# A change to a kernel

A Trainium2 kernel in raw Bass. Each change is traced through the code before it is run; then its result is given, and at the end why.

## The inputs

From the reference program:

~~~python
kernel_name = 'mk_conv_seq_d1_conv_nhwc192_r4_ff4c45'
~~~

The reference program's inputs, by name, type and shape:

~~~text
x: float32 [16, 56, 56, 48]
L0_conv_norm1_g: float32 [48]
L0_conv_norm1_b: float32 [48]
L0_conv_qkv_w: float32 [48, 144]
L0_conv_qkv_b: float32 [144]
L0_conv_rpb_table: float32 [169, 6]
L0_conv_proj_w: float32 [48, 48]
L0_conv_proj_b: float32 [48]
L0_conv_norm2_g: float32 [48]
L0_conv_norm2_b: float32 [48]
L0_conv_fc1_w: float32 [48, 192]
L0_conv_fc1_b: float32 [192]
L0_conv_fc2_w: float32 [192, 48]
L0_conv_fc2_b: float32 [48]
~~~

## The kernel

This version passes the check below. Parts that the changes do not touch are left out, as marked.

~~~python
import numpy as np
import concourse.bass as bass
from concourse import mybir
from contextlib import ExitStack
B, H, W, C = 16, 56, 56, 48
WS, SS, NH = 7, 3, 6
N = WS * WS
HD = C // NH
HID = 4 * C
NWX = W // WS
EPS = 1e-5
UW = 16
UNITS = B * (H // WS) * NWX // UW
EDGE = UNITS - UNITS // (H // WS)
TOK = UW * N
CH = 7
PT = TOK // CH
HALF = TOK // 2
PAIRS = UW // 2
G, HP = 2, 3
GP = 64
AP_ = GP + N
FULL = 128
KQ = 32
KD = HP * HD
MROW = KQ + KD
HEADS = HP * G
LOW = HD * HEADS
ROWS = LOW + HD * HEADS
TROW = ROWS
HL = 2 * C + 1
COLS = HP * N
CP = HD + 1
# ... lines 34 to 42 left out
WV = 2 * FULL
WF1 = WV + C
WF1B = WF1 + FULL
WP = WF1B + 2 * FULL
WCOLS = WP + C
HTOK = 4 * PT
GW = HTOK + FULL - PT
WPS = WCOLS
YW = C + 1
EARLY = 7
LATE = UNITS - 5
DEEP = 4
# ... lines 55 to 60 stand in the diff
          (slice(KROWS + 19, KROWS + 20), 0, slice(LOW, LOW + 1)))
def exists(u):
    return not isinstance(u, int) or 0 <= u < UNITS
def done(u):
    return min(max(u + 1, 0), UNITS) if isinstance(u, int) else u + 1
def wait(engine, semaphore, value):
    if not (isinstance(value, int) and value <= 0):
        engine.wait_ge(semaphore, value)
# ... lines 69 to 72 left out
def swin_block_kernel(nc, x, weights, gains, shifts, w2, b2, rpb, headrow_d, grow_d, maskt, ident, onescol, out):
    f32, f16, bf16 = mybir.dt.float32, mybir.dt.float16, mybir.dt.bfloat16
    ALU, ACT, AX = mybir.AluOpType, mybir.ActivationFunctionType, mybir.AxisListType
    ctx = ExitStack()
    with ctx:
        def sb(name, shape, dt, within=ctx):
            return within.enter_context(nc.sbuf_tensor(name, shape, dt))
        def sem(name):
            return ctx.enter_context(nc.semaphore(name))
        xres_all = sb("xres", [AP_, UNITS, CH * C], f32)
        xres = xres_all[0:PT, :, :]
        nmean = sb("nmean", [PT, UNITS, CH], f32)
        nmean2 = sb("nmean2", [PT, UNITS, CH], f32)
        sqsum2 = sb("sqsum2", [PT, UNITS, CH], f32)
        rstd2 = sb("rstd2", [PT, UNITS, CH], f32)
        early, middle, last = slice(0, EARLY), slice(EARLY, LATE), slice(LATE, UNITS)
        xc = [sb(f"xc{i}", [PT, CH, C], f32) for i in range(2)]
        sq = sb("sq", [PT, CH, C], f32)
        ssum = sb("ssum", [PT, CH], f32)
        sqsum = sb("sqsum", [PT, CH], f32)
        var = sb("var", [PT, CH], f32)
        rstd = sb("rstd", [PT, CH], f32)
# ... lines 95 to 103 stand in the diff
        wh = sb("wh", [HL, WCOLS + 1], f16)
        wl = sb("wl", [HL, WCOLS + 1], f16)
        w2h = sb("w2h", [128, 3, C], f16)
        w2l = sb("w2l", [128, 3, C], f16)
        b2t = sb("b2t", [PT, C], f32)
        b2r = sb("b2r", [1, 2, CH, C], f16)
        ones = sb("ones", [1, FULL], f16)
        idt = sb("idt", [FULL, FULL], f16)
# ... lines 112 to 114 left out
        psT = aux.bitcast(f16)
        psM = banks[2].bitcast(f16)[:, 6 * FULL:6 * FULL + AP_]
        s_x = [sem(f"x_loaded{i}") for i in range(2)]
        s_const = sem("weights_loaded")
        s_tabs = sem("tables_loaded")
        s_prep = sem("weights_prepared")
# ... lines 121 to 139 left out
        s_klow = sem("k_low_ready")
# ... lines 141 to 148 left out
        s_sb = sem("score_operands_ready")
        s_tb = [sem(f"tscore_operands_ready{i}") for i in range(2)]
        s_qg = sem("q_blocks_ready")
        s_kg = [sem(f"k_blocks_of_group{g}_ready") for g in range(G)]
        s_kz = sem("k_groups_cleared")
# ... lines 154 to 161 stand in the diff
        s_s = sem("scores_full")
        s_max = sem("rowmax_ready")
        s_m16 = sem("m16_ready")
        s_mtp = sem("m_transposed")
        s_mT = sem("mT_ready")
# ... lines 167 to 190 left out
        s_hT = [sem(f"mlp_x_transposed{i}") for i in range(DEEP)]
# ... lines 192 to 197 left out
        NCONST, NTABS, NZERO = 16 * 5, 16 * 6, 16 * 6
# ... lines 199 to 211 left out
        def mlp_centre(pool, u, par):
            wait(pool, s_mxn, done(u - 2))
            nc.gpsimd.tensor_tensor(xc[par][:, :, :], x_of(u), spread(of_unit(nmean2, u)), ALU.add).then_inc(s_mxc, 1)
        def mlp_scale(pool, u, par):
            pool.wait_ge(s_mxc, done(u))
            wait(pool, s_mlo, done(u - 2))
# ... lines 218 to 232 left out
        def spread(column):
            return column.unsqueeze(2).to_broadcast([PT, CH, C])
        def ln_sum(dve, u, n):
            wait(dve, s_mean, n - 1)
# ... lines 237 to 240 left out
        def ln_centre(pool, u, par, n):
            wait(pool, s_xn, n - 2)
# ... lines 243 to 245 left out
        def ln_square(act, par, n):
            wait(act, s_sqsum, n - 1)
            act.wait_ge(s_xc, n)
            nc.scalar.activation(sq[:, :, :], xc[par][:, :, :], ACT.Square).then_inc(s_sq, 1)
        def ln_sum_squares(dve, n):
            dve.wait_ge(s_sq, n)
            wait(dve, s_var, n - 1)
# ... lines 253 to 257 left out
        def ln_rsqrt(pool, n):
            wait(pool, s_xn, n - 1)
            pool.wait_ge(s_var, n)
            nc.gpsimd.tensor_tensor(rstd[:, :], var[:, :], mhalf[:, :], ALU.pow).then_inc(s_pow, 1)
        def ln_scale(pool, par, n):
            wait(pool, s_xlo, n - 1)
            pool.wait_ge(s_pow, n + 1)
            nc.gpsimd.tensor_tensor(xn[:, :, :], xc[par][:, :, :], rstd[:, :].unsqueeze(2).to_broadcast([PT, CH, C]),
                                    ALU.mult).then_inc(s_xn, 1)
        def ln_high(act, n):
            act.wait_ge(s_xn, n)
            wait(act, s_xtp, n - 1)
# ... lines 270 to 274 left out
        def x_transposes(pe, n):
            pe.wait_ge(s_xlo, n)
            for c in range(CH):
                i = nc.tensor.transpose(psT[:, c * PT:(c + 1) * PT], xtok[:, c, :], idt[0:PT, 0:PT])
            i.then_inc(s_xtp, 1)
        actx = ExitStack()
        ctx.enter_context(actx)
        def sba(name, shape, dt):
# ... lines 283 to 292 stand in the diff
        bs_h = sba("bs_h", [AP_, 4, COLS], f16)
        bt_h = sba("bt_h", [AP_, 4, COLS], f16)
        bt_l = sba("bt_l", [AP_, 4, COLS], f16)
# ... lines 296 to 302 stand in the diff
        QAB = [sba(f"QAB{i}", [FULL, 2, UW, N], f16) for i in range(2)]
        KA = [sba(f"KA{i}", [FULL, UW, N], f16) for i in range(2)]
        KM = sba("KM", [FULL, UW, N], f16)
        QAg = [sba(f"QAg{i}", [FULL, UW, G, GP], f16) for i in range(2)]
        KAh = [sba(f"KAh{i}", [FULL, HP, UW, N], f16) for i in range(2)]
        KAg = [sba(f"KAg{i}", [FULL, UW, G, GP], f16) for i in range(2)]
        Qh = [sba(f"Qh{i}", [FULL, 2, HP, UW, N], f16) for i in range(2)]
        Vn = [sba(f"Vn{i}", [FULL, 2, G, PAIRS * HP, CP], f16) for i in range(2)]
        Vb = [sba(f"Vb{i}", [FULL, 2, 2, G, PAIRS * HP * CP], f16) for i in range(2)]
        rowmax = sba("rowmax", [AP_, UW, HP], f32)
        m16 = sba("m16", [AP_, FULL], f16)
        mT = sba("mT", [HP * UW, AP_], f16)
        p32 = [sba(f"p32_{i}", [AP_, HP, 2, GP], f32) for i in range(4)]
        pl = [sba(f"pl{i}", [AP_, HP, 2, GP], f16) for i in range(4)]
        rsum = sba("rsum", [AP_, 2, 4 * HP, G], f32)
        on = sba("on", [AP_, PAIRS, C], f32)
        otok = sba("otok", [AP_, PAIRS, FULL], f16)
        OT = sba("OT", [HL, TOK + FULL - PT], f16)
        xc2 = sba("xc2", [PT, CH, C], f32)
        sq2 = sba("sq2", [PT, CH, C], f32)
        def p_high(p):
            return p32[p % 4][:, :, :, :].bitcast(bf16)[:, :, :, 1::2]
        def attention_phase(e, step, weights, tables):
            step(-3, 1, False)
            step(-2, 0, False)
            if weights:
                weights()
            if tables:
                tables()
            for t in range(-1, 5):
                step(t, t % 2, False)
            with e.Fori(5, EDGE - 2, 2) as i:
                step(i, 1, False)
                step(i + 1, 0, False)
            for t in range(EDGE - 1, EDGE + 2):
                step(t, t % 2, False)
            with e.Fori(EDGE + 2, UNITS - 5, 2) as i:
                step(i, 0, True)
                step(i + 1, 1, True)
            for t in range(UNITS - 4, UNITS + 5):
                step(t, t % 2, True)
        def wrapped(u, late):
            return u >= EDGE if isinstance(u, int) else late
        block = actx.enter_context(nc.Block())
        @block.sync
        def _(sp):
            def load(u, par):
                wait(sp, s_x[par], 8 * (u - par))
                sp.dma_start(xres[:, bass.ds(u, 1), :], x[bass.ds(u, 1), :, :].rearrange("u p n -> p u n")).then_inc(s_x[par], 16)
            load(0, 0)
            sp.dma_start(w32[0:2 * C], weights[0:2 * C]).then_inc(s_const, 16)
            sp.dma_start(w32[2 * C:HL], weights[2 * C:HL]).then_inc(s_const, 16)
            load(1, 1)
            for dst, src in ((rpb32[0:PT], rpb[0:PT]), (rpb32[PT:AP_], rpb[PT:AP_]), (mask32[0:PT], maskt[0:PT]),
                             (mask32[PT:AP_], maskt[PT:AP_]), (w2f[:], w2), (b2t[:], b2)):
                sp.dma_start(dst, src).then_inc(s_tabs, 16)
            def clear_blocks():
                sp.wait_ge(s_vz, 1)
                zeros = KAh[1][:, :, :, :].rearrange("p a w n -> p (a w n)")
                for k in Qh:
                    for level in range(2):
                        sp.dma_start(k[:, level, :, :, :].rearrange("p a w n -> p (a w n)"), zeros).then_inc(s_zero, 16)
                for k in Vb:
                    flat = k[:, :, :, :, :].rearrange("p l w g n -> p (l w g n)")
                    sp.dma_start(flat, zeros[:, 0:8 * PAIRS * HP * CP]).then_inc(s_zero, 16)
# ... lines 368 to 387 stand in the diff
                             KAg[par][0:LOW, :, :, :].rearrange("p w g n -> p (w g n)")).then_inc(s_kb[par], 16)
            def step(t, par, late):
                new = 1 - par
                if isinstance(t, int) and t == 0:
                    sp.wait_ge(s_zero, NZERO)
                    sp.wait_ge(s_expanded, 1)
# ... lines 394 to 400 stand in the diff
                        sp.dma_start(Qh[new][TROW + g:TROW + g + 1, 1, :, :, :].rearrange("o a w n -> o (a w) n"),
                                     mT[:, g * GP:g * GP + N]).then_inc(s_mrow, 16)
                if exists(t + 1):
                    sp.wait_ge(s_klow, 2 * done(t + 1))
                    for hp in range(HP):
                        sp.dma_start(KAh[new][hp:ROWS:HP, hp, :, :], KA[new][hp:ROWS:HP, :, :]).then_inc(s_sb, 16)
                if exists(t):
                    if not exists(t + 1):
                        sp.wait_ge(s_qlow, 2 * done(t))
# ... lines 410 to 421 stand in the diff
                    for w in range(2):
                        for g in range(G):
# ... lines 424 to 440 stand in the diff
                    load(t + 5, new)
                if isinstance(t, int) and t == EDGE + 1:
                    load(t + 6, par)
                if isinstance(t, int) and UNITS + 2 <= t < UNITS + 2 + FRONT:
                    u = t - UNITS - 2
# ... lines 446 to 452 stand in the diff
            pool.wait_ge(s_pow, 1)
            for k in KAh:
                i = nc.gpsimd.memset(k[:, :, :, :], 0.0)
            i.then_inc(s_vz, 1)
            def step(t, par, late):
# ... lines 458 to 464 left out
                    low(t - 2, 3)
                    low(t - 2, 4)
                if exists(t + 2):
                    ln_rsqrt(pool, t + 3)
                if exists(t - 2):
# ... lines 470 to 475 stand in the diff
                if exists(t - 1):
                    low(t - 1, 0)
                if exists(t + 3):
                    ln_centre(pool, t + 3, 1 - par, t + 4)
                if exists(t - 1):
                    low(t - 1, 1)
                    low(t - 1, 2)
                if exists(t - 4):
                    pool.wait_ge(s_xres, done(t - 4))
                    wait(pool, s_sq2, done(t - 5))
                    nc.gpsimd.tensor_tensor(xc2[:, :, :], x_of(t - 4), spread(of_unit(nmean2, t - 4)), ALU.add).then_inc(s_xc2, 1)
                if isinstance(t, int) and t == UNITS + 1:
# ... lines 488 to 493 left out
                if isinstance(t, int) and t == UNITS + 1:
# ... lines 495 to 497 left out
            def prepare_tables():
                chain = [0]
                def link(i):
                    chain[0] += 1
                    i.then_inc(s_tlink, 1)
                    pool.wait_ge(s_tlink, chain[0])
                pool.wait_ge(s_scaled, 1)
                bias = [rpb32[:, k:k + 1, :].to_broadcast([AP_, 4, COLS]) for k in range(2)]
                nc.gpsimd.tensor_tensor(bs_h[:, :, :], mask32[:, :, :], bias[0], ALU.add)
# ... lines 507 to 513 stand in the diff
                act.dma_start(dst[:], src).then_inc(s_const, 16)
            def step(t, par, late):
                new = 1 - par
                def k_high(j):
                    act.wait_ge(s_kfull, 2 * (t + 1) + j + 1)
                    wait(act, s_klow, 2 * t + j + 1)
                    nc.scalar.activation(KM[:, 8 * j:8 * j + 8, :], lin[:, 0:HALF].rearrange("p (w n) -> p w n", n=N),
                                         ACT.Copy, scale=lorow[:, 0:1]).then_inc(s_khigh, 1)
                def q_high(j):
                    src = (aux, lin)[j][:, 0:HALF].rearrange("p (w n) -> p w n", n=N)
                    act.wait_ge(s_qfull, 2 * (t + 1) + j + 1)
                    if j == 0:
                        wait(act, s_qg, done(t - 1))
                        if exists(t - 1):
                            act.wait_ge(s_tb[new], blocks_of(t - 1, new))
                    nc.scalar.activation(QAB[new][:, 0, 8 * j:8 * j + 8, :], src, ACT.Copy,
# ... lines 530 to 537 left out
                def exp(u, p):
                    act.wait_ge(s_st, PAIRS * u + p + 1)
                    wait(act, s_pv, PAIRS * u + p - 3)
                    src = st[p % 2][0:AP_, 0:2 * COLS].rearrange("p (w a n) -> p w a n", w=2, n=N)
                    nc.scalar.activation(p32[p % 4][:, :, :, 0:N].rearrange("p a w n -> p w a n"), src, ACT.Exp,
                                         scale=1.0 / SB).then_inc(s_exp, 1)
                if exists(t - 2):
                    exp(t - 2, 4)
# ... lines 546 to 551 stand in the diff
                    act.wait_ge(s_otp, done(t - 3))
                    nc.scalar.activation(OT[:, 0:TOK].rearrange("p (w n) -> p w n", n=N),
                                         psT[0:HL, :].rearrange("p (w n) -> p w n", n=GP)[:, :, 0:N],
                                         ACT.Copy).then_inc(s_OT, 1)
                if exists(t - 5):
                    act.wait_ge(s_xc2, done(t - 5))
                    wait(act, s_sqsum2, done(t - 6))
# ... lines 559 to 565 left out
                if isinstance(t, int) and t == UNITS + 1:
                    act.wait_ge(s_var2, 1)
                    deviation(slice(0, LATE)).then_inc(s_std2, 1)
                if exists(t):
                    wait(act, s_st, PAIRS * done(t - 2))
                    act.wait_ge(s_klow, 2 * done(t))
                    nc.scalar.activation(KAg[par][0:KROWS, :, 0, 0:N], KA[par][0:KROWS, :, :], ACT.Copy,
                                         scale=grow[0:KROWS, 0:1]).then_inc(s_kg[0], 1)
# ... lines 574 to 579 left out
                if exists(t):
                    nc.scalar.activation(KAg[par][0:KROWS, :, 1, 0:N], KA[par][0:KROWS, :, :], ACT.Copy,
                                         scale=grow[0:KROWS, 1:2]).then_inc(s_kg[1], 1)
# ... lines 583 to 598 left out
                    nc.scalar.activation(otok[:, :, 0:C], on[:, :, :], ACT.Copy).then_inc(s_ohi, 1)
                if exists(t + 1):
                    v_high()
                if exists(t + 3):
                    ln_square(act, new, t + 4)
# ... lines 604 to 615 stand in the diff
            nc.tensor.matmul(banks[0][0:HL, 0:WF1], shift[:, 0, :], w32[0:C, 0:WF1], start=True, stop=True).then_inc(s_prep_p, 1)
            nc.tensor.matmul(banks[6][0:HL, 0:WP - WF1], shift[:, 1, :], w32[0:C, WF1:WP], start=True, stop=True)\
              .then_inc(s_prep_p, 1)
            def step(t, par, late):
                new = 1 - par
# ... lines 621 to 624 left out
                def k_piece(j):
                    if j == 0:
                        pe.wait_ge(s_xT, done(t + 1))
                        wait(pe, s_xres, done(t - 4))
                        if not exists(t - 4):
                            wait(pe, s_qlow, 2 * done(t))
# ... lines 631 to 633 left out
                def q_piece(j):
                    if j == 0:
                        wait(pe, s_OT, done(t - 3))
                        if not exists(t - 3):
                            wait(pe, s_vlow, done(t))
# ... lines 639 to 641 left out
                def v_piece():
# ... lines 643 to 646 left out
                    for p in range(PAIRS):
                        tok = xT[new][:, 2 * p:2 * p + 2, :].rearrange("p w n -> p (w n)")
                        dst = aux[:, 0:PAIRS * C].rearrange("p (g a n) -> p g a n", g=G, n=HP * HD)[:, :, p, :]
                        nc.tensor.matmul(dst, tok, wh[:, WV:WV + C].rearrange("p (g n) -> p g n", g=G), start=True, stop=False)
                        i = nc.tensor.matmul(dst, tok, wl[:, WV:WV + C].rearrange("p (g n) -> p g n", g=G), start=False, stop=True)
                    i.then_inc(s_vfull, 1)
                def out_piece():
                    pe.wait_ge(s_OT, done(t - 3))
                    wait(pe, s_qlow, 2 * done(t + 1))
                    if not exists(t + 1):
                        wait(pe, s_xres, done(t - 4))
                    for c in range(CH):
                        tok = OT[:, c * PT:c * PT + FULL]
                        dst = lin[:, c * YW:(c + 1) * YW]
                        nc.tensor.matmul(dst, tok, wh[:, WP:WP + YW], start=True, stop=False)
                        i = nc.tensor.matmul(dst, tok, wl[:, WP:WP + YW], start=False, stop=True)
                    i.then_inc(s_out, 1)
                def bias_pair(bank, table, in_last_strip, p, start):
                    kind = 2 * in_last_strip
                    if p % 4 == 3:
                        src = table[:, kind:kind + 2, :]
                    else:
                        src = table[:, kind:kind + 1, :].to_broadcast([AP_, 2, COLS])
                    nc.tensor.matmul(bank[:, 0:2 * COLS].rearrange("p (w n) -> p w n", w=2), idt[0:AP_, :], src,
                                     start=start, stop=False, skip_group_check=True)
                def scores(u, upar, p):
                    bank = sc[:, p % 2, :]
                    if p == 0 and isinstance(u, int) and u == 0:
                        pe.wait_ge(s_tables, 1)
                    if p == 0:
                        pe.wait_ge(s_sb, 16 * HP * done(u))
                        pe.wait_ge(s_qg, done(u))
                    if p % 2 == 0:
                        wait(pe, s_max, PAIRS // 2 * u + p // 2)
                    bias_pair(bank, bs_h, wrapped(u, late), p, True)
                    for w in range(2):
                        i = nc.tensor.matmul(bank[:, w * COLS:(w + 1) * COLS],
                                             QAg[upar][:, 2 * p + w, :, :].rearrange("p g n -> p (g n)"),
                                             KAh[upar][:, :, 2 * p + w, :], start=False, stop=True, skip_group_check=True)
                    i.then_inc(s_s, 1)
                def t_scores(u, upar, p):
                    bank = st[p % 2]
                    if p == 0:
                        pe.wait_ge(s_tb[upar], blocks_of(u, upar))
                        for g in range(G):
# ... lines 692 to 699 stand in the diff
                        for level in range(2):
                            i = nc.tensor.matmul(bank[:, w * COLS:(w + 1) * COLS],
                                                 (KAg, KB)[level][upar][:, 2 * p + w, :, :].rearrange("p g n -> p (g n)"),
                                                 Qh[upar][:, level, :, 2 * p + w, :], start=False, stop=True, skip_group_check=True)
                    i.then_inc(s_st, 1)
                def pv(u, upar, p):
                    pe.wait_ge(s_pl, PAIRS * u + p + 1)
                    if p == 0:
                        pe.wait_ge(s_vb[upar], v_blocks_of(u, upar))
                    if p % 4 == 0:
                        wait(pe, s_norm, 2 * (u - 1) + p // 4 + 1)
                    for hp in range(HP):
                        at = (p % 4 * HP + hp) * 2 * G * CP
                        dst = po[p // 4][:, at:at + 2 * G * CP].rearrange("p (w g d) -> p w g d", w=2, g=G)
                        for k, (pr, level) in enumerate(((p_high(p), 0), (p_high(p), 1), (pl[p % 4], 0))):
                            v = Vb[upar][0:AP_, level, :, :, (p * HP + hp) * CP:(p * HP + hp + 1) * CP]
                            i = nc.tensor.matmul(dst, pr[:, hp, :, :].rearrange("p w n -> p (w n)"), v,
                                                 start=(k == 0), stop=(k == 2))
                    i.then_inc(s_pv, 1)
                if isinstance(t, int) and t == 2:
                    pe.wait_ge(s_prep, 2)
                if exists(t - 1):
                    pe.wait_ge(s_m16, done(t - 1))
# ... lines 723 to 728 stand in the diff
                        pe.wait_ge(s_vlow, done(t))
                    else:
                        wait(pe, s_OT, done(t - 4))
# ... lines 732 to 740 stand in the diff
                if exists(t):
                    scores(t, par, 2)
                    scores(t, par, 3)
                if exists(t + 1):
                    k_piece(1)
# ... lines 746 to 748 left out
                if exists(t):
                    scores(t, par, 4)
                    scores(t, par, 5)
# ... lines 752 to 758 left out
                if exists(t):
                    scores(t, par, 6)
                if exists(t + 1):
                    q_piece(1)
                if exists(t):
                    scores(t, par, 7)
# ... lines 765 to 781 left out
                if exists(t - 1):
                    t_scores(t - 1, new, 4)
                    t_scores(t - 1, new, 5)
                    pv(t - 1, new, 1)
                if exists(t + 1):
# ... lines 787 to 792 stand in the diff
        @block.vector
        def _(dve):
            chain = [0]
            def link(i):
                chain[0] += 1
                i.then_inc(s_link, 1)
                dve.wait_ge(s_link, chain[0])
            for k in (*QAg, *KAg):
                i = nc.vector.memset(k[:, :, :, :], 0.0)
            i.then_inc(s_kz, 1)
# ... lines 803 to 807 left out
            def clear_values():
                for k in Vn:
                    link(nc.vector.memset(k[:, :, :, :, HD:CP], 0.0))
                    for w in range(2):
                        nc.vector.memset(k[w * GP:w * GP + N, 0, :, :, HD:CP], SV / SO)
            def clear_outputs():
# ... lines 814 to 817 left out
                for k in pl:
                    nc.vector.memset(k[:, :, :, N:GP], 1.0)
                nc.vector.memset(m16[:, :], 0.0)
                nc.vector.memset(rowmax[:, :, :], 0.0)
                for k in p32:
                    nc.vector.memset(k[:, :, :, N:GP], 1.0)
            def expand_low(strip, part):
                rows = low_rows[strip].rearrange("p a (i w) n -> p a i w n", i=2)
                if part < HP:
                    return nc.vector.tensor_copy(rows[:, part, :, 0:NWX - 1, :],
                                                 bt_l[:, 2 * strip, part * N:(part + 1) * N].unsqueeze(1).unsqueeze(1)
                                                 .to_broadcast([AP_, 2, NWX - 1, N]))
                return nc.vector.tensor_copy(rows[:, :, :, NWX - 1, :],
                                             bt_l[:, 2 * strip + 1, :].rearrange("p (a n) -> p a n", n=N).unsqueeze(2)
                                             .to_broadcast([AP_, HP, 2, N]))
            flat = "p w n -> p (w n)"
            def step(t, par, late):
                new = 1 - par
                def k_low(j):
                    piece = slice(8 * j, 8 * j + 8)
                    dve.wait_ge(s_khigh, 2 * (t + 1) + j + 1)
                    if j == 0:
                        for g in range(G):
                            wait(dve, s_kg[g], done(t - 1))
                        wait(dve, s_sb, 16 * HP * done(t - 1))
# ... lines 843 to 845 left out
                def q_low(j):
                    piece = slice(8 * j, 8 * j + 8)
                    dve.wait_ge(s_qhigh, 2 * (t + 1) + j + 1)
                    nc.vector.scalar_tensor_tensor(QAB[new][0:LOW, 1, piece, :],
                                                   (aux, lin)[j][0:LOW, 0:HALF].rearrange("p (w n) -> p w n", n=N),
                                                   SQ / (SX * SWT), QAB[new][0:LOW, 0, piece, :],
# ... lines 852 to 859 left out
                def block(dst, src, g):
                    return nc.vector.tensor_scalar(dst[:, :, g, 0:N], src, grow[:, g:g + 1], None, ALU.mult)
                def rmax(p):
                    dve.wait_ge(s_s, PAIRS * t + p + 2)
                    if p == 0:
                        wait(dve, s_m16, done(t - 1))
                    nc.vector.tensor_reduce(rowmax[:, 2 * p:2 * p + 4, :].rearrange("p (k w) a -> p k (w a)", k=2),
                                            sc[0:AP_, :, 0:2 * COLS].rearrange("p k (a n) -> p k a n", n=N),
                                            AX.X, ALU.max).then_inc(s_max, 1)
                def invert_sums(b):
                    dve.wait_ge(s_pv, PAIRS * (t - 2) + 4 * b + 4)
                    sums = po[b][0:AP_, 0:4 * HP * 2 * G * CP].rearrange("p (a w g d) -> p a w g d", w=2, g=G, d=CP)[:, :, 0, :, HD]
                    nc.vector.reciprocal(rsum[:, b, :, :], sums).then_inc(s_rsum, 1)
                def normalize(b):
                    dve.wait_ge(s_rsum, 2 * (t - 2) + b + 1)
                    for w in range(2):
                        r = slice(w * GP, w * GP + N)
                        o = po[b][r, 0:4 * HP * 2 * G * CP].rearrange("p (a w g d) -> p a w g d", w=2, g=G, d=CP)[:, :, w, :, :]
                        dst = on[r, 4 * b:4 * b + 4, :].rearrange("p a (h g d) -> p (a h) g d", g=G, d=HD)
                        rs = rsum[r, b, :, :]
                        i = nc.vector.tensor_tensor(dst, o[:, :, :, 0:HD], rs.unsqueeze(3).to_broadcast([N, 4 * HP, G, HD]),
                                                    ALU.mult)
                    i.then_inc(s_norm, 1)
                if isinstance(t, int) and t == UNITS + 1:
                    dve.wait_ge(s_sqsum2, LATE)
                    half_variance(slice(0, LATE)).then_inc(s_var2, 1)
                if exists(t - 1):
                    dve.wait_ge(s_mtp, done(t - 1))
                    wait(dve, s_mrow, 16 * G * done(t - 2))
                    nc.vector.tensor_copy(mT[:, :], psM[0:HP * UW, :]).then_inc(s_mT, 1)
                if exists(t + 2):
                    ln_sum_squares(dve, t + 3)
                if isinstance(t, int) and t == -2:
                    clear_outputs()
                    scale_weights()
                if exists(t):
# ... lines 896 to 906 stand in the diff
                    k_low(1)
                if exists(t - 2):
                    invert_sums(0)
                if exists(t):
                    rmax(4)
# ... lines 912 to 914 left out
                if exists(t - 2):
                    wait(dve, s_olo, done(t - 3))
                    normalize(0)
                if isinstance(t, int) and t == UNITS:
# ... lines 919 to 922 left out
                    b2 = b2t[0:1, :].unsqueeze(1).to_broadcast([1, CH, C])
# ... lines 924 to 927 left out
                if isinstance(t, int) and t == -1:
# ... lines 929 to 934 left out
                if exists(t):
                    rmax(6)
# ... lines 937 to 941 left out
                if exists(t + 1):
                    wait(dve, s_s, PAIRS * done(t - 1))
# ... lines 944 to 947 left out
                if exists(t):
                    dve.wait_ge(s_max, PAIRS // 2 * done(t))
                    nc.vector.tensor_scalar(m16[:, 0:HP * UW].rearrange("p (a w) -> p a w", a=HP),
                                            rowmax[:, :, :].rearrange("p w a -> p a w"), -1.0 / SM, LOGP * SB / SM,
                                            ALU.mult, ALU.add).then_inc(s_m16, 1)
                if exists(t - 3):
                    dve.wait_ge(s_out, done(t - 3))
                    y = lin[0:PT, 0:CH * YW].rearrange("p (c n) -> p c n", n=YW)
# ... lines 956 to 959 left out
                if isinstance(t, int) and t == UNITS + 1:
                    dve.wait_ge(s_std2, 1)
                    link(invert_deviation(early))
                    link(square_times_variance(nc.vector, early, link))
                    refined(early).then_inc(s_rstd2, 1)
                if isinstance(t, int) and UNITS + 2 <= t < UNITS + 2 + FRONT:
                    mlp_low(dve, t - UNITS - 2, t - UNITS - 2)
                if isinstance(t, int) and t == -1:
# ... lines 968 to 970 left out
                if isinstance(t, int) and t == 0:
                    prepare_late_weights()
                if isinstance(t, int) and 0 < t <= HP:
                    expand_low(1, t - 1)
                if isinstance(t, int) and t == HP + 1:
                    expand_low(1, HP).then_inc(s_expanded, 1)
            row = w32[2 * C:HL, :]
            def scale_weights():
                link(nc.vector.memset(wqkv[:, 0:WV], 0.0))
                nc.vector.memset(wqkv[2 * C:HL, WK + TROW:WK + TROW + G], SM / SQ)
                dve.wait_ge(s_const, NCONST)
                link(nc.vector.tensor_reduce(lorow[:, :], idt[:, LOW:ROWS], AX.X, ALU.add))
                nc.vector.tensor_scalar(lorow[:, :], lorow[:, :], SQ / (SX * SWT), None, ALU.mult)
                for g in range(G):
                    nc.vector.tensor_reduce(grow[:, g:g + 1], idt[:, g:FULL:G], AX.X, ALU.add)
                dve.wait_ge(s_prep_p, 2)
                link(nc.vector.tensor_tensor(row[:, 0:WF1], row[:, 0:WF1], banks[0][2 * C:HL, 0:WF1], ALU.add))
                link(nc.vector.tensor_scalar(w32[0:2 * C, 0:WF1], w32[0:2 * C, 0:WF1], gain[:, 0:1], None, ALU.mult))
                link(nc.vector.tensor_scalar(w32[:, WQ:WQ + FULL], w32[:, WQ:WQ + FULL], float(HD ** -0.5), None, ALU.mult))
            def prepare_weights():
                for j in range(HEADS):
                    at = j % G * KQ + j % HP * HD
                    for half in range(2):
                        first = half * LOW + j
                        nc.vector.tensor_copy(wqkv[:, WQ:WV].rearrange("p (a n) -> p a n", a=2)
                                              [:, :, first:first + HEADS * (HD - 1) + 1:HEADS],
                                              w32[:, WQ:WV].rearrange("p (a n) -> p a n", a=2)[:, :, at:at + HD])
# ... lines 998 to 1001 left out
                link(nc.vector.tensor_scalar(wh[:, WQ:WF1], wqkv[:, :], SWT, None, ALU.mult))
                nc.vector.scalar_tensor_tensor(wl[:, WQ:WF1], wqkv[:, :], SWT, wh[:, WQ:WF1],
                                               ALU.mult, ALU.subtract).then_inc(s_prep, 1)
            def prepare_late_weights():
                link(nc.vector.tensor_tensor(row[:, WF1:WP], row[:, WF1:WP], banks[6][2 * C:HL, 0:WP - WF1], ALU.add))
                link(nc.vector.tensor_scalar(w32[0:2 * C, WF1:WP], w32[0:2 * C, WF1:WP], gain[:, 1:2], None, ALU.mult))
                link(nc.vector.tensor_scalar(wh[:, WF1:WCOLS], w32[:, WF1:WCOLS], SWT, None, ALU.mult))
                link(nc.vector.scalar_tensor_tensor(wl[:, WF1:WCOLS], w32[:, WF1:WCOLS], SWT, wh[:, WF1:WCOLS],
# ... lines 1010 to 1016 left out
                link(nc.vector.tensor_scalar(w2h[:, :, :], w2f[:, :, :], SWT, None, ALU.mult))
                nc.vector.scalar_tensor_tensor(w2l[:, :, :].rearrange(f), w2f[:, :, :].rearrange(f), SWT,
                                               w2h[:, :, :].rearrange(f), ALU.mult, ALU.subtract).then_inc(s_prep, 1)
            attention_phase(dve, step, prepare_weights, None)
        actx.close()
        gel = [sb(f"gel{i}", [128, 3, GW], f32) for i in range(2)]
        gl = [sb(f"gl{i}", [128, 3, GW], f16) for i in range(2)]
        ybuf = [sb(f"ybuf{i}", [PT, CH * C], f32) for i in range(2)]
        def fresh(u):
            return exists(u) and not (isinstance(u, int) and u < FRONT)
# ... lines 1027 to 1030 left out
        def hT_landed(u, slot):
            return 16 // DEEP * (u - slot) + 16
# ... lines 1033 to 1042 left out
        def _(sp):
            def step(t, slot):
# ... lines 1045 to 1057 left out
        def _(pool):
            def step(t, slot):
# ... lines 1060 to 1078 left out
        def _(act):
            def step(t, slot):
                par = slot % 2
                def gelu(k):
# ... lines 1083 to 1085 left out
                    if k == 0:
                        wait(act, s_y, t - 1)
# ... lines 1088 to 1104 left out
        def _(pe):
            def step(t, slot):
                par = slot % 2
                if exists(t):
                    pe.wait_ge(s_hT[slot], hT_landed(t, slot))
                    wait(pe, s_g, 3 * (t - 1))
                    for k in range(2):
                        lo, hi = (0, HTOK) if k == 0 else (HTOK, TOK)
                        dst = banks[3 * par + k][:, 0:hi - lo]
                        nc.tensor.matmul(dst, wh[:, WF1:WF1 + FULL], hT_of(slot, lo, hi), start=True, stop=False)
                        nc.tensor.matmul(dst, wl[:, WF1:WF1 + FULL], hT_of(slot, lo, hi), start=False, stop=True).then_inc(s_h, 1)
# ... lines 1116 to 1122 left out
                if exists(t - 1):
# ... lines 1124 to 1126 left out
                    wait(pe, s_yo, t - 2)
# ... lines 1128 to 1132 left out
                    for c in range(CH):
                        k, at = c // 4, (c % 4) * PT
                        dst = banks[7 - par][:, c * C:(c + 1) * C]
# ... lines 1136 to 1143 left out
        def _(dve):
# ... lines 1145 to 1151 left out
            def step(t, slot):
# ... lines 1153 to 1174 left out
                if exists(t - 1):
                    dve.wait_ge(s_y, done(t - 1))
                    wait(dve, s_store[1 - par], 8 * (t - 1 - (1 - par)))
# ... lines 1178 to 1194 left out
    for k, at in enumerate((WQ, WK)):
# ... lines 1196 to 1207 left out
def _position_bias(table):
    i = np.arange(N)
    r, c = i // WS, i % WS
    at = (r[:, None] - r[None, :] + WS - 1) * (2 * WS - 1) + (c[:, None] - c[None, :] + WS - 1)
    out = np.zeros((AP_, 2, HP, N), np.float32)
    for g in range(G):
        for hp in range(HP):
# ... lines 1215 to 1240 left out
        for hp in range(HP):
# ... lines 1242 to 1273 left out
~~~

## The check

Each version is built for the chip and then run in the instruction-level simulator with its race detector on. The run must end, and the outputs must be finite and agree with the reference within bounds. A version can fail by a data race, a semaphore race, a deadlock, NaN or inf, wrong values, a read of memory that it has not written, or a refusal by the build. The simulator fills memory that was never written with NaN and refuses most reads of bytes that still belong to an earlier tile.

## Change 1, to the kernel above

~~~diff
--- before.py
+++ after.py
@@ -55,6 +55,7 @@
 FRONT = 2
 KROWS = TROW + G
 BLR = HP * UW * N
+KB_AT = 2 * (WCOLS + WF1)
 PLACES = ((slice(LOW, ROWS), 1, slice(0, LOW)), (slice(KROWS, FULL), 1, slice(GP, GP + FULL - KROWS)),
           (slice(KROWS, KROWS + 16), 0, slice(GP + FULL - KROWS, GP + FULL - KROWS + 16)),
           (slice(KROWS + 16, KROWS + 19), 0, slice(GP + FULL - KROWS + 16, AP_)),
@@ -95,9 +96,9 @@
         mhalf = sb("mhalf", [PT, CH], f32)
         xn = sb("xn", [PT, CH, C], f32)
         xtok = sb("xtok", [PT, CH, FULL], f16)
-        hT_flat = sb("hT_all", [FULL, 4 * UW * FULL // 2], f16)
+        hT_flat = sb("hT_all", [FULL, KB_AT + UW * FULL], f16)
         hT_all = hT_flat[:, 0:DEEP * CH * PT].rearrange("p (d n) -> p d n", d=DEEP)
-        htok_all = sb("htok_all", [PT + 1, DEEP - 1, CH * FULL], f16)
+        htok_all = sb("htok_all", [FULL, DEEP - 1, CH * FULL], f16)
         hT = [hT_all[:, i, :].rearrange("p (c n) -> p c n", n=PT) for i in range(DEEP)]
         htok = [xtok, *(htok_all[0:PT, i, :].rearrange("p (c n) -> p c n", n=FULL) for i in range(DEEP - 1))]
         mxn = [xn, sq]
@@ -154,8 +155,9 @@
         s_kb = [sem(f"second_k_blocks_ready{i}") for i in range(2)]
         s_expanded = sem("bias_low_expanded")
         s_saved = sem("last_strip_bias_saved")
-        s_rows = sem("bias_low_rows_placed")
-        s_ident = sem("identity_rows_placed")
+        s_rowq = sem("bias_low_rows_in_q_placed")
+        s_rows = [sem(f"bias_low_rows_in_blocks_placed{i}") for i in range(2)]
+        s_ident = [sem(f"identity_rows_placed{i}") for i in range(2)]
         s_vz = sem("k_blocks_cleared")
         s_zero = sem("q_and_v_blocks_cleared")
         s_vb = [sem(f"v_blocks_ready{i}") for i in range(2)]
@@ -283,10 +285,10 @@
             return sb(name, shape, dt, actx)
         room = hT_all[:, :, :].rearrange("p d n -> p (d n)").bitcast(f32)
         w32, wqkv = room[0:HL, 0:WCOLS], room[0:HL, WCOLS:WCOLS + WF1]
-        AT = WCOLS + WF1
-        w2f = room[:, AT:AT + 3 * C].rearrange("p (k n) -> p k n", n=C)
-        rpb32 = room[0:AP_, AT + 3 * C:AT + 3 * C + 2 * COLS].rearrange("p (k n) -> p k n", n=COLS)
-        mask32 = htok_all[:, :, :].rearrange("p d n -> p (d n)").bitcast(f32)[0:AP_, 0:4 * COLS].rearrange("p (k n) -> p k n", n=COLS)
+        tables32 = htok_all[:, :, :].rearrange("p d n -> p (d n)").bitcast(f32)
+        mask32 = tables32[0:AP_, 0:4 * COLS].rearrange("p (k n) -> p k n", n=COLS)
+        rpb32 = tables32[0:AP_, 4 * COLS:6 * COLS].rearrange("p (k n) -> p k n", n=COLS)
+        w2f = tables32[:, 6 * COLS:6 * COLS + 3 * C].rearrange("p (k n) -> p k n", n=C)
         gain = sba("gain", [2 * C, 2], f32)
         shift = sba("shift", [C, 2, HL], f32)
         wpsum = sba("wpsum", [HL, 1], f32)
@@ -296,7 +298,7 @@
         lorow = sba("lorow", [FULL, 1], f32)
         grow = sba("grow", [FULL, G], f32)
         xT = [sba(f"xT{i}", [HL, UW, GP], f16) for i in range(2)]
-        KB = [hT_flat[:, i * UW * FULL:(i + 1) * UW * FULL].rearrange("p (w g n) -> p w g n", g=G, n=GP) for i in range(2)]
+        KB = [hT_flat[:, at:at + UW * FULL].rearrange("p (w g n) -> p w g n", g=G, n=GP) for at in (KB_AT, 0)]
         low_rows = [xres_all[:, UNITS - 8 + 4 * i:UNITS - 4 + 4 * i, :].rearrange("p u c -> p (u c)").bitcast(f16)[:, 0:BLR]
                     .rearrange("p (a w n) -> p a w n", a=HP, n=N) for i in range(2)]
         strip_rows = nc.dram_tensor("strip_rows", (AP_, BLR), f16, kind="Internal").ap()
@@ -368,20 +370,29 @@
             def place_in_q(par, rows):
                 for hp in range(HP):
                     sp.dma_start(QAB[par][LOW + hp:ROWS:HP, 1, :, :].rearrange("p w n -> p (w n)"),
-                                 rows[hp:LOW:HP, hp * UW * N:(hp + 1) * UW * N]).then_inc(s_rows, 16)
+                                 rows[hp:LOW:HP, hp * UW * N:(hp + 1) * UW * N]).then_inc(s_rowq, 16)
             def place_in_blocks(par, rows):
-                for dst, level, src in PLACES:
-                    sp.dma_start(Qh[par][dst, level, :, :, :].rearrange("p a w n -> p (a w n)"), rows[src, :]).then_inc(s_rows, 16)
-            PLACED = 16 * (HP + len(PLACES))
-            def place_identity():
+                for hp, others in ((0, slice(1, 3)), (1, slice(0, 3, 2)), (2, slice(0, 2))):
+                    src = rows[hp:LOW:HP, :].rearrange("p (a m) -> p a m", a=HP)[:, others, :]
+                    sp.dma_start(Qh[par][LOW + hp:ROWS:HP, 1, others, :, :].rearrange("p a w n -> p a (w n)"), src)\
+                      .then_inc(s_rows[par], 16)
+                for dst, level, src in PLACES[1:]:
+                    sp.dma_start(Qh[par][dst, level, :, :, :].rearrange("p a w n -> p (a w n)"), rows[src, :]).then_inc(s_rows[par], 16)
+            def place_identity(par, level):
+                for dst, at, src in PLACES:
+                    if at == level:
+                        n = dst.stop - dst.start
+                        sp.dma_start((KAg, KB)[level][par][dst, :, :, :].rearrange("p w g n -> p w (g n)"),
+                                     idt[src, :].unsqueeze(1).to_broadcast([n, UW, FULL])).then_inc(s_ident[par], 16)
+            def place_constants(par):
+                sp.dma_start(KB[par][TROW:KROWS, :, :, :].rearrange("p w g n -> p (w g n)"),
+                             KAg[0][TROW:KROWS, :, :, :].rearrange("p w g n -> p (w g n)")).then_inc(s_ident[par], 16)
+            def place_identities():
+                sp.wait_ge(s_kz, 1)
+                sp.wait_ge(s_const, NCONST)
                 for par in range(2):
-                    for dst, level, src in PLACES:
-                        k = (KAg, KB)[level][par]
-                        n = dst.stop - dst.start
-                        sp.dma_start(k[dst, :, :, :].rearrange("p w g n -> p w (g n)"),
-                                     idt[src, :].unsqueeze(1).to_broadcast([n, UW, FULL])).then_inc(s_ident, 16)
-                    sp.dma_start(KB[par][TROW:KROWS, :, :, :].rearrange("p w g n -> p (w g n)"),
-                                 KAg[0][TROW:KROWS, :, :, :].rearrange("p w g n -> p (w g n)")).then_inc(s_ident, 16)
+                    place_identity(par, 0)
+                place_identity(0, 1)
             def second_block(u, par):
                 sp.wait_ge(s_kg[1], done(u))
                 sp.dma_start(KB[par][0:LOW, :, :, :].rearrange("p w g n -> p (w g n)"),
@@ -394,7 +405,6 @@
                     early = low_rows[0].rearrange("p a w n -> p (a w n)")
                     for k in range(2):
                         place_in_q(k, early)
-                        place_in_blocks(k, early)
                 if exists(t - 1):
                     sp.wait_ge(s_mT, done(t - 1))
                     for g in range(G):
@@ -410,12 +420,13 @@
                         sp.wait_ge(s_vlow, done(t))
                     wait(sp, s_st, PAIRS * done(t - 2))
                     if isinstance(t, int) and t == 0:
-                        sp.wait_ge(s_rows, 2 * PLACED)
+                        sp.wait_ge(s_rowq, 16 * 2 * HP)
                     if isinstance(t, int) and EDGE <= t < EDGE + 2:
-                        place_in_blocks(par, strip_rows)
-                        sp.wait_ge(s_rows, (3 + t - EDGE) * PLACED)
+                        sp.wait_ge(s_rowq, 16 * HP * (3 + t - EDGE))
                     for hp in range(HP):
                         sp.dma_start(Qh[par][hp:ROWS:HP, :, hp, :, :], QAB[par][hp:ROWS:HP, :, :, :]).then_inc(s_tb[par], 16)
+                    if isinstance(t, int) and t == 1:
+                        sp.wait_ge(s_prep, 2)
                     if not (isinstance(t, int) and t == 0):
                         second_block(t, par)
                     wait(sp, s_pv, PAIRS * done(t - 2))
@@ -424,17 +435,22 @@
                             sp.dma_start(Vb[par][g * GP:(g + 1) * GP, :, w, g, :],
                                          Vn[par][w * GP:(w + 1) * GP, :, g, :, :].rearrange("p l a d -> p l (a d)"))\
                               .then_inc(s_vb[par], 16)
-                if isinstance(t, int) and t == 0:
-                    sp.wait_ge(s_kz, 1)
-                    sp.wait_ge(s_prep, 2)
-                    sp.wait_ge(s_kg[1], 1)
-                    place_identity()
-                    second_block(t, par)
+                if isinstance(t, int) and 0 <= t < 2:
+                    if t == 0:
+                        second_block(t, par)
+                    else:
+                        place_identity(par, 1)
+                    place_constants(par)
+                    place_in_blocks(par, low_rows[0].rearrange("p a w n -> p (a w n)"))
                 if isinstance(t, int) and t == 4:
                     sp.wait_ge(s_expanded, 2)
-                    sp.dma_start(strip_rows, low_rows[1].rearrange("p a w n -> p (a w n)")).then_inc(s_saved, 16)
+                    saved = low_rows[1].rearrange("p a w n -> p (a w n)")
+                    sp.dma_start(strip_rows[0:PT], saved[0:PT, :]).then_inc(s_saved, 16)
+                    sp.dma_start(strip_rows[PT:AP_], saved[PT:AP_, :]).then_inc(s_saved, 16)
+                if isinstance(t, int) and EDGE <= t < EDGE + 2:
+                    place_in_blocks(par, strip_rows)
                 if isinstance(t, int) and EDGE - 1 <= t < EDGE + 1:
-                    sp.wait_ge(s_saved, 16)
+                    sp.wait_ge(s_saved, 32)
                     sp.wait_ge(s_tb[new], blocks_of(t - 1, new))
                     place_in_q(new, strip_rows)
                 if exists(t + 5) and not late:
@@ -446,7 +462,7 @@
                     sp.wait_ge(s_st, PAIRS * UNITS)
                     sp.wait_ge(s_mlo, done(u))
                     mlp_transpose(sp, u)
-            attention_phase(sp, step, clear_blocks, None)
+            attention_phase(sp, step, clear_blocks, place_identities)
         @block.gpsimd
         def _(pool):
             nc.gpsimd.memset(mhalf[:, :], -0.5).then_inc(s_pow, 1)
@@ -470,6 +486,8 @@
                     low(t - 2, 5)
                 if exists(t + 2):
                     ln_scale(pool, par, t + 3)
+                if isinstance(t, int) and t == -2:
+                    prepare_tables()
                 if exists(t - 2):
                     low(t - 2, 6)
                     low(t - 2, 7)
@@ -507,7 +525,7 @@
                 link(nc.gpsimd.tensor_tensor(bt_h[:, :, :], mask32[:, :, :], bias[1], ALU.add))
                 link(nc.gpsimd.tensor_tensor(mask32[:, :, :], mask32[:, :, :], bias[1], ALU.add))
                 nc.gpsimd.tensor_tensor(bt_l[:, :, :], mask32[:, :, :], bt_h[:, :, :], ALU.subtract).then_inc(s_tables, 1)
-            attention_phase(pool, step, None, prepare_tables)
+            attention_phase(pool, step, None, None)
         @block.scalar
         def _(act):
             for dst, src in ((shift, shifts), (gain, gains), (idt, ident)):
@@ -546,6 +564,8 @@
                     exp(t - 2, 5)
                 if exists(t + 2):
                     ln_variance_scalar(act, t + 3)
+                if isinstance(t, int) and t == -2:
+                    scale_tables()
                 if exists(t + 1):
                     k_high(0)
                 if exists(t - 3):
@@ -604,12 +624,13 @@
                 if isinstance(t, int) and t == UNITS + 2:
                     for u in range(FRONT):
                         mlp_high(act, u, u)
-            def tables():
+            def scale_tables():
                 act.wait_ge(s_tabs, NTABS)
                 nc.scalar.activation(mask32[:, :, :], mask32[:, :, :], ACT.Copy, scale=SB)
                 nc.scalar.activation(rpb32[:, :, :], rpb32[:, :, :], ACT.Copy, scale=SB).then_inc(s_scaled, 1)
+            def weights():
                 act.wait_ge(s_prep, 1)
-            attention_phase(act, step, None, tables)
+            attention_phase(act, step, weights, None)
         @block.tensor
         def _(pe):
             pe.wait_ge(s_const, NCONST)
@@ -692,8 +713,9 @@
                             pe.wait_ge(s_kg[g], done(u))
                         pe.wait_ge(s_mrow, 16 * G * done(u))
                         pe.wait_ge(s_kb[upar], 8 * (u - upar) + 16)
-                        if isinstance(u, int) and u == 0:
-                            pe.wait_ge(s_ident, 2 * 16 * (len(PLACES) + 1))
+                        if isinstance(u, int) and (0 <= u < 2 or u == EDGE):
+                            pe.wait_ge(s_ident[upar], 16 * (len(PLACES) + 1))
+                            pe.wait_ge(s_rows[upar], 16 * (HP + len(PLACES) - 1) * (1 + u // EDGE))
                     wait(pe, s_exp, PAIRS * u + p - 1)
                     bias_pair(bank, bt_h, wrapped(u, late), p, True)
                     for w in range(2):
@@ -723,6 +745,9 @@
                     nc.tensor.transpose(psM, m16[:, :], idt[0:AP_, 0:AP_]).then_inc(s_mtp, 1)
                 if exists(t + 1):
                     k_piece(0)
+                if exists(t):
+                    wait(pe, s_mT, done(t - 1))
+                    scores(t, par, 1)
                 if exists(t - 3):
                     pe.wait_ge(s_olo, done(t - 3))
                     if exists(t):
@@ -732,9 +757,6 @@
                     for k in range(PAIRS):
                         i = nc.tensor.transpose(psT[:, k * FULL:k * FULL + AP_], otok[:, k, :], idt[0:AP_, 0:AP_])
                     i.then_inc(s_otp, 1)
-                if exists(t):
-                    wait(pe, s_mT, done(t - 1))
-                    scores(t, par, 1)
                 if exists(t - 2):
                     t_scores(t - 2, par, 6)
                     pv(t - 2, par, 3)
@@ -787,6 +809,8 @@
                     scores(t + 1, new, 0)
                 if exists(t - 1):
                     pv(t - 1, new, 2)
+                if isinstance(t, int) and t == EDGE + 1:
+                    pe.wait_ge(s_rows[par], 2 * 16 * (HP + len(PLACES) - 1))
             def tables():
                 pe.wait_ge(s_prep, 1)
             attention_phase(pe, step, None, tables)
@@ -896,11 +920,11 @@
                     rmax(0)
                 if exists(t + 1):
                     k_low(0)
-                if exists(t):
-                    rmax(2)
                 if exists(t + 3):
                     dve.wait_ge(s_x[new], 8 * (t + 3 - new) + 16)
                     ln_sum(dve, t + 3, t + 4)
+                if exists(t):
+                    rmax(2)
                 if isinstance(t, int) and t == -3:
                     clear_tokens()
                 if exists(t + 1):
~~~

### Trace

1. Hunks in order:
- `KB_AT` is new. `hT_flat` grows and `htok_all` gets 128 partitions.
- `s_rows` and `s_ident` split per parity; `s_rowq` is new.
- `w2f` and `rpb32` move from `room` to `htok_all`. `KB` moves to offsets `(KB_AT, 0)`.
- SP: `place_in_blocks`, `place_identity` and `place_constants` are split. Identities go before step -1, constants and blocks into steps 0 and 1, strip blocks later in steps EDGE and EDGE+1. The strip save becomes two DMAs.
- Pool `prepare_tables` and ACT `scale_tables` move into step -2. ACT keeps its `s_prep` wait in `weights`.
- PE: new `s_ident`/`s_rows` waits, and `scores(t, par, 1)` is issued earlier.
- DVE: `ln_sum` goes before `rmax(2)`.

2. Sizes. WF1 = 304, WCOLS = 736, so `KB_AT` = 2080 and `hT_flat` has 2080 + 2048 = 4128 fp16 columns, 64 bytes above the former 4096. `w32` and `wqkv` end at fp32 column 1040, which is fp16 column 2080. `KB[0]` is 2080..4128 and does not touch them. `KB[1]` is 0..2048 and lies on both. `htok_all` has 3*896/2 = 1344 fp32 columns: mask 0..588, rpb 588..882, `w2f` 882..1026. All fit, and `w2f` has its 128 partitions.

3. Can `KB[1]` be written while weights are still read? The first writes are `second_block(1, 1)` and `place_identity(1, 1)`, both after `sp.wait_ge(s_prep, 2)` at t = 1. The second `s_prep` increment ends `prepare_late_weights`, whose `w32` readers are linked. Closed. `KB[0]` gets identities before step -1, but no table is left there.

4. Identity sources: `s_const` reaches NCONST = 80 from five DMAs, `idt` among them. `s_kz` covers the `KAg` memset. Level 0 writes partitions 98..117, while ACT writes `KAg[par][0:KROWS]` with KROWS = 98. They are disjoint.

5. Counts. Per parity, `s_ident` has 3 level-0, 2 level-1 and 1 constant DMA: 6*16 = 96, equal to `16 * (len(PLACES) + 1)`. `s_rows` has 3 + 4 = 7 DMAs, 112, equal to the wait. `s_rowq` is 96 at t = 0, then 144 and 192 at EDGE = 56 and 57. At u = 56, `1 + u // EDGE` is 2, so `s_rows[0]` must reach 224. Unit 57's `t_scores` would fall in the loop, so `t == EDGE + 1` waits on `s_rows[1]` for 224. `s_saved` reaches 32 by two DMAs.

6. Could the early table work deadlock? ACT step -2 does the variance of unit 0, then `scale_tables`, which waits for 96 from six SP loads issued before any step. Pool finishes `ln_scale` of unit 0, then waits `s_scaled`. ACT's later `ln_square` needs Pool's following `ln_centre`, which is after `prepare_tables`. The chain runs forward. ACT's `weights` waits for DVE's `prepare_weights`, in the same slot as before.

7. Block writes. The three strided DMAs write `others`, never `hp`, so they miss the `QAB` copy in `Qh`. `PLACES[1:]` writes partitions 98 and up, while the row maxima go to 96 and 97. At t = 56 the destination was last read by `t_scores(54)`, and `wait(sp, s_st, PAIRS * done(t - 2))` precedes. `strip_rows` is read after `s_saved` reached 32. The read of `low_rows[0]` is seen complete by PE long before the load of unit 56.

8. `scores(t, par, 1)` moves above the `otok` transposes and keeps its `s_mT` wait, so `psM` has been read. `ln_sum` before `rmax(2)` still waits for its x load, issued at least two steps before. No cycle appears.

9. `place_constants(par)` reads a fixed buffer: source `KAg[0][TROW:KROWS, ...]`, partitions 96 and 97, all groups and columns. It is called at t = 0 with par 0 and at t = 1 with par 1. Is the second read finished before ACT rewrites `KAg[0]`? The rewrite for unit 2 is in ACT step 2: `activation(KAg[par][0:KROWS, :, 0, 0:N], ...)` with par = 0, covering partitions 96 and 97.

10. Waits directly before that write: `wait(act, s_st, PAIRS * done(t - 2))` is `s_st >= 8`, and `act.wait_ge(s_klow, 2 * done(t))` is `s_klow >= 6`. The first says `t_scores(0, 7)` is complete. The second says DVE finished K for unit 2, which is DVE step 1 work guarded by `s_sb` and `s_kg`. Neither concerns the new DMA.

11. Who observes that DMA? It increments `s_ident[1]`. Its only waiter is PE in `t_scores(u, upar, 0)` with upar = 1, first for u = 1. By `s_st`'s numbering, `t_scores(1, 0)` makes count 9, after count 8 of `t_scores(0, 7)`. It also needs `s_mrow` for unit 1, issued by SP in step 2. ACT may therefore pass `s_st >= 8` before PE observes `s_ident[1]`.

12. Could another semaphore close it? `s_tb[1]`, waited in `q_high(0)`, belongs to DMAs issued before `second_block(1)`, hence before the constant copy. `s_kb[1]` is likewise issued earlier and read only in `t_scores(u, upar, 0)` with upar = 1, first for u = 1. SP never waits for `s_ident`. The Trainium skill's DMA page says that only the full completion semaphore shows a DMA finished, and that DMAs on one queue are not ordered. Even queue order would not help, since ACT's printed waits up to the write need no SP DMA issued after the copy.

13. Before the change, both constant copies were issued at t = 0 and PE waited for the whole `s_ident` before `t_scores(0, 0)`, so `s_st >= 8` covered them. The new parity 1 copy loses that cover. The parity 0 copy keeps it through `s_ident[0]` at u = 0. Omitted ACT lines 574 to 579 come after the group 0 write and cannot protect it.

14. The bytes rewritten are probably the same constants, so values would hardly move. The read by DMA and the write by ACT remain unordered accesses to `KAg[0]`, partitions 96 to 97. Everything else traced closes. The forecast is a data race met around step 2; the remaining doubt is whether the detector sees it, as the copy usually lands early.

Verdict before the run: it fails with a data race (chance of passing: 35 in 100).

### Result

The version failed with a data race.

~~~text
RaceCondition: Single-core race (core 0)
WRITE(KAg0) without proper synchronization with prior op READ(KAg0) that updates identity_rows_placed1 to 96, but this WRITE only waited on identity_rows_placed1 >= 16. The prior op is SDMA packets on HWDGE queue of SP (qSPDynamicHW) engines 0,1 (#71 on engine 0).
Prior Instruction I-140 :  SP DMACopy out=[dt.float16@hT_all_set+396288:[[4128, 2], [1, 2048]]] in=[dt.float16@KAg0_set+196608:[[2048, 2], [1, 2048]]] queue=qSPDynamicHW mode=Copy oob_is_err=True cce_op=AluOpType.bypass single_packet=False ant_dge_precooked=False  update:S[identity_rows_placed1]+=16
Current Instruction I-1261 : ACT Activation wait:S[k_low_ready]>=6 out=[dt.float16@KAg0_set:[[2048, 98], [128, 16], [1, 49]]] in=[dt.float16@KA0_set:[[784, 98], [1, 784]], 0, dt.float32@grow_set:[[2, 98], [1, 1]], 0] func=ActivationFunctionType.Copy  update:S[k_blocks_of_group0_ready]++1
~~~

## Trying a fix

Steps 9 to 13 found it: I-140 is `place_constants(1)`, raising `s_ident[1]` to 96; I-1261 is ACT's unit 2 write of `KAg[0]`, whose `s_klow >= 6` misses that read. Reading `KAg[par]` lets the existing unit 1 wait cover the parity 1 copy.

~~~diff
--- before.py
+++ after.py
@@ -387,5 +387,5 @@
             def place_constants(par):
                 sp.dma_start(KB[par][TROW:KROWS, :, :, :].rearrange("p w g n -> p (w g n)"),
-                             KAg[0][TROW:KROWS, :, :, :].rearrange("p w g n -> p (w g n)")).then_inc(s_ident[par], 16)
+                             KAg[par][TROW:KROWS, :, :, :].rearrange("p w g n -> p (w g n)")).then_inc(s_ident[par], 16)
             def place_identities():
                 sp.wait_ge(s_kz, 1)
~~~

`second_block(1, 1)` has waited for `s_kg[1] >= 2`, so `KAg[1]` is filled. ACT next rewrites it for unit 3 after `s_st >= 16`, which follows the wait of `t_scores(1, 0)` for `s_ident[1]`. Counts and space stay equal. Rows 96 and 97 are likely the same constants in both parities, though the lines that fill `KA` are partly left out. A second race hidden behind the first is the main risk. Chance of passing: 87 in 100.

The patched version passed the check.

The run confirms that the race is gone and that the check meets no second one; the patched version was not run on a chip. The patch cures the fault: the parity 1 copy reads `KAg[1]`, whose next writer follows the wait for `s_ident[1]`. It adds no wait and gives up no part of the change. That both parities hold equal constants was the forecast's guess at left-out lines, and the passing outputs agree with it within the check's bounds. By the printed code, an ACT wait for `s_ident[1]` to reach 96 before the unit 2 write would also order the two; it was not run.

## Why change 1 failed

The deciding rule is the race detector's: an engine's write must be ordered after the completion of an earlier DMA's read of the same bytes. The Trainium skill's DMA page agrees that only the full semaphore count shows completion. Before the change, both copies were issued at t = 0 and PE waited for all of `s_ident` before the first `t_scores`, so ACT's `s_st` wait covered both.

On a chip the overlap is possible too. Rows 96 and 97 serve `KB` for every later unit after a single copy, so the rewritten bytes are likely equal and the harm is unclear (not run).

The trace in hindsight. Step 1 is too broad where it puts the identities before step -1: `place_identity(1, 1)` is issued in step 1, as step 3 says, and nothing later in the trace rests on the slip. Steps 9 to 11 hold and decided the case. The message settles step 14's doubt whether the detector would see the race. Step 13 names what protected the same read in the passing kernel. Step 14's equal bytes stay an estimate for the rewrite of `KAg[0]`: the patched version passes with `KAg[par]` as the source, which fits equal constants in both parities but does not test that overlap.

To carry over. When a copy moves to a later pipeline step, or the wait for its semaphore does, check that the source buffer's next writer is still ordered after the copy's full completion count, directly or through another engine's wait. A source index left at 0 while the destination uses `par` needs its own trace.
